# A change to a kernel

A Trainium2 kernel in raw Bass for eight cores. Each change is traced through the code before it is run; then its result is given, and at the end why.

## The inputs

From the reference program:

~~~python
kernel_name = 'mk_seq_postln_d1_jaxref_1024_0dbc5d'
def setup_inputs(seed: int = 0):
    np.random.seed(seed)
    _w = jnp.asarray
    def _L0_attn_setup():
        import jax, jax.numpy as jnp
        import numpy as np
        B, L, D, H = (4, 4096, 1024, 16)
        HD = D // H
        SCALE = 1.0 / np.sqrt(HD)
        key = jax.random.key(seed)
        ks = jax.random.split(key, 6)
        x = jax.random.normal(ks[0], (B, L, D), dtype=jnp.float32)
        Wqkv_w = jax.random.normal(ks[1], (3 * D, D), dtype=jnp.float32) * (1.0 / np.sqrt(D))
        Wqkv_b = jax.random.normal(ks[2], (3 * D,), dtype=jnp.float32) * 0.02
        out_w = jax.random.normal(ks[3], (D, D), dtype=jnp.float32) * (1.0 / np.sqrt(D))
        out_b = jax.random.normal(ks[4], (D,), dtype=jnp.float32) * 0.02
        gamma_raw = jax.random.uniform(ks[5], (H,), dtype=jnp.float32, minval=0.0, maxval=2.0)
        return {'x': x, 'Wqkv_w': Wqkv_w, 'Wqkv_b': Wqkv_b, 'out_w': out_w, 'out_b': out_b, 'gamma_raw': gamma_raw}
    _L0_attn_in = _L0_attn_setup()
    def _L0_ffn_setup():
        import jax, jax.numpy as jnp
        import numpy as np
        D_IN, D_HID = (1024, 4096)
        def _ternary(key, shape):
            return jax.random.randint(key, shape, -1, 2).astype(jnp.float32)
        def _tlin(x, w, s):
            return jnp.einsum('bsi,oi->bso', x, w) * s
        key = jax.random.key(seed)
        ks = jax.random.split(key, 12)
        inv = lambda fan: 1.0 / np.sqrt(fan).astype(np.float32)
        return {'x': jax.random.normal(ks[0], (4, 2048, D_IN), dtype=jnp.float32), 'w1_w': _ternary(ks[1], (D_HID, D_IN)), 'w1_s': jax.random.uniform(ks[2], (D_HID,), dtype=jnp.float32) * inv(D_IN), 'w2_w': _ternary(ks[3], (D_HID, D_IN)), 'w2_s': jax.random.uniform(ks[4], (D_HID,), dtype=jnp.float32) * inv(D_IN), 'h1_w': _ternary(ks[5], (D_HID, D_HID)), 'h1_s': jax.random.uniform(ks[6], (D_HID,), dtype=jnp.float32) * inv(D_HID), 'h2_w': _ternary(ks[7], (D_HID, D_HID)), 'h2_s': jax.random.uniform(ks[8], (D_HID,), dtype=jnp.float32) * inv(D_HID), 'w3_w': _ternary(ks[9], (D_IN, D_HID)), 'w3_s': jax.random.uniform(ks[10], (D_IN,), dtype=jnp.float32) * inv(D_HID)}
    _L0_ffn_in = _L0_ffn_setup()
    _d = {
        "L0_attn_x": _L0_attn_in["x"],
        "L0_attn_Wqkv_w": _L0_attn_in["Wqkv_w"],
        "L0_attn_Wqkv_b": _L0_attn_in["Wqkv_b"],
        "L0_attn_out_w": _L0_attn_in["out_w"],
        "L0_attn_out_b": _L0_attn_in["out_b"],
        "L0_attn_gamma_raw": _L0_attn_in["gamma_raw"],
        "L0_ffn_w1_w": _L0_ffn_in["w1_w"],
        "L0_ffn_w1_s": _L0_ffn_in["w1_s"],
        "L0_ffn_w2_w": _L0_ffn_in["w2_w"],
        "L0_ffn_w2_s": _L0_ffn_in["w2_s"],
        "L0_ffn_h1_w": _L0_ffn_in["h1_w"],
        "L0_ffn_h1_s": _L0_ffn_in["h1_s"],
        "L0_ffn_h2_w": _L0_ffn_in["h2_w"],
        "L0_ffn_h2_s": _L0_ffn_in["h2_s"],
        "L0_ffn_w3_w": _L0_ffn_in["w3_w"],
        "L0_ffn_w3_s": _L0_ffn_in["w3_s"],
    }
    _x0 = _d["L0_attn_x"]
    _d["L0_attn_x"] = jax.random.normal(jax.random.fold_in(jax.random.key(seed), 1), (8, 2048, 1024), dtype=_x0.dtype)
    del _x0
    return _d
~~~

## The kernel

This version passes the check below. Parts that the changes do not touch are left out, as marked.

~~~python
import numpy as np
from contextlib import ExitStack
import concourse.bass as bass
import concourse.mybir as mybir
from concourse.bass_utils import run_bass_kernel_spmd
F32 = mybir.dt.float32
BF16 = mybir.dt.bfloat16
AF = mybir.ActivationFunctionType
ALU = mybir.AluOpType
D = 1024
T = 2048
H = 16
TW = 512
NW = T // TW
NCORE = 8
NCH = T // 128
CF = {}
_o = 0
for _n, _w in (("qkb", 16), ("outb", 8), ("s1", 32), ("s2", 32), ("s1h", 32), ("s2h", 32), ("s3", 8),
               ("gam", 16), ("l0125", 1), ("eps", 1), ("emat", 128), ("tri", 128), ("t1m", 128), ("cvr", 64)):
    CF[_n] = (_o, _w)
    _o += _w
NCF = _o
LEAD = (0, 1, 1, 0)
FILLS = [[(2, 1, 2, 1)] * 4,
         [(2, 2, 2, 2), (2, 2, 2, 2), (3, 2, 2, 2), (2, 2, 2, 2)],
         [(2, 2, 2, 2), (2, 2, 2, 2), (3, 2, 2, 2), (2, 2, 2, 2)],
         [(2, 2, 2, 2), (2, 2, 2, 2), (3, 2, 2, 2), (3, 2, 2, 2)]]
PRE = 24
PRE_BANK = (3, 4, 7, 0, 1, 2, 5, 6)
def q_tiles(w):
    return [("qk", w, ot) for ot in range(8)]
def k_tiles(w):
    return [("qk", w, ot) for ot in range(8, 16)]
def v_tiles(w):
    return [("v", w, i) for i in (range(8) if w == 0 else (0, 2, 4, 6, 1, 3, 5, 7))]
WFROM = (6, 1)
def u_tiles(tb):
    return [("u", tb, ot, th, wi) for i in range(WFROM[tb]) for ot in (i, i + 16) for th in range(2) for wi in range(2)]
def pair_no(tb, i):
    return i - WFROM[0] if tb == 0 else 16 - WFROM[0] + i - WFROM[1]
WORDER = (1, 7, 6, 4, 5, 2, 3)
def made(tb, i, product, w):
    return 14 * pair_no(tb, i) + 2 * WORDER.index(product) + w + 1
B22, B11, T1, T4, T3, T7, T6 = range(7)
GROUPS = [("h1", m) for m in range(16)] + [("h2", m) for m in range(16)] + [("w3", m) for m in range(4)]
NG = len(GROUPS)
PLACE = {("h1", 0): (0, 1, 2, 3, 4, 5, 6), ("h2", 0): (7, 8, 2, 3, 4, 0, 1), ("w3", 0): (5, 6, 2, 3, 4, 7, 8),
         ("h1", 1): (2, 3, 4, 5, 6, 7, 8), ("h2", 1): (0, 1, 4, 5, 6, 2, 3), ("w3", 1): (7, 8, 4, 5, 6, 0, 1)}
ROWS_AT = {0: 0, 1: 2}
PLAIN = (0, 16, 32)
NEXT = {"h1": "h2", "h2": "w3"}
def prod(tb, g, k=0):
    return tb * (NG * 7 + len(PLAIN)) + g * 7 + sum(x < g for x in PLAIN) + k
def seven(tb, g):
    return tb * (NG - len(PLAIN)) + g - sum(x < g for x in PLAIN)
PAIR_A = {0: ((2, 7), (3, 8), (1, 9)), 1: ((8, 7), (9, 2), (1, 3))}
ROUND = (0, 4, 5, 6)
def unit_of(tb, g, role):
    if role in ("A11", "A12", "A21"):
        if g == 0 and role == "A21":
            return 10
        return PAIR_A[tb][("A11", "A12", "A21").index(role)][g % 2]
    if g == 0 and role == "A22":
        return 11
    return ROUND[(g + ("A22", "S5", "S2", "S1").index(role)) % 4]
def tile_order():
    tiles = v_tiles(0) + q_tiles(0) + k_tiles(0)
    first = []
    u0 = u_tiles(0)
    for w in range(NW):
        first.append(len(tiles))
        op = [("op", w - 1, oc) for oc in range(8)]
        stat = [("lm", w - 1), ("lq", w - 1)]
        if w == 0:
            tiles += v_tiles(1) + q_tiles(1) + k_tiles(1)
        elif w + 1 < NW:
            q = q_tiles(w + 1)
            v = v_tiles(w + 1)
            tiles += q[:1] + op + q[1:] + v[:2] + stat + v[2:] + k_tiles(w + 1)
        else:
            tiles += op + u0[:8] + stat + u0[8:24]
    after = len(tiles)
    u0 = u0[24:]
    tiles += u0[:4] + [("op", 3, oc) for oc in range(8)] + u0[4:16] + [("lm", 3), ("lq", 3)] + u0[16:]
    ends = [len(tiles)]
    u1 = u_tiles(1)
    tiles += u1[:8] + [("lm", 4), ("lq", 4), ("lm", 5), ("lq", 5)] + u1[8:]
    ends.append(len(tiles))
    tiles += [("lm", 6), ("lq", 6), ("lm", 7), ("lq", 7)]
    return tiles, first, after, ends
def panel_of(tile):
    tb, ot = tile[1:3]
    return tb * 32 + 2 * (ot % 16) + ot // 16
def build():
    nc = bass.Bass("TRN2", target_bir_lowering=False)
    def din(name, shape, dtype=F32):
        return nc.dram_tensor(name, list(shape), dtype, kind="ExternalInput").ap()
    xT = din("xT", (D, T))
    wT = din("wT", (D, 3 * D))
    vb = din("vb", (128, D))
    outT = din("outT", (D, D))
    w12 = din("w12", (32, 128, 2048))
    h1p = din("h1p", (32, 128, 4096))
    h2p = din("h2p", (32, 128, 4096))
    w3p = din("w3p", (8, 128, 4096))
    cfp = din("cfp", (128, NCF))
    cbp = din("cbp", (128, 256), BF16)
    yT = nc.dram_tensor("yT", [D, T], F32, kind="ExternalOutput").ap()
    x1d = nc.dram_tensor("x1d", [128, 16384], BF16, kind="Internal").ap()
    spd = nc.dram_tensor("spd", [4, 128, 15, 1024], BF16, kind="Internal").ap()
    TILES, STEP0, AFTER, ENDS = tile_order()
    NT = len(TILES)
    AT = {t: d for d, t in enumerate(TILES)}
    RING = (6, 7, 0, 1, 2, 3, 4, 5)
    def bank_of(d):
        if d < PRE:
            return PRE_BANK[d % 8]
        if d < AFTER:
            return d % 3
        if d < ENDS[0]:
            return RING[(d - ENDS[0]) % 8]
        if d < ENDS[1]:
            return RING[(d - ENDS[0]) % 8]
        return RING[d - ENDS[1]]
    BANK = [bank_of(d) for d in range(NT)]
    USE = []
    seen = [0] * 8
    UEND = []
    for d, b in enumerate(BANK):
        if d in ENDS:
            UEND.append(list(seen))
        USE.append(seen[b])
        seen[b] += 1
    PFIRST, PLAST = {}, {}
    for d, tl in enumerate(TILES):
        if tl[0] == "u":
            PFIRST.setdefault(panel_of(tl), d)
            PLAST[panel_of(tl)] = d
    PAIRS = [d for d in range(NT) if TILES[d][0] == "u" and TILES[d][4] == 1]
    PAIRNO = {d: j for j, d in enumerate(PAIRS)}
    with ExitStack() as ctx:
        e = ctx.enter_context
        R = e(nc.sbuf_tensor("R", [128, 65536], BF16))
        X1T = e(nc.sbuf_tensor("X1T", [128, 16384], BF16))
        PB = e(nc.sbuf_tensor("PB", [128, 16384], BF16))
        MB = e(nc.sbuf_tensor("MB", [128, 512], F32))
        VR = e(nc.sbuf_tensor("VR", [128, 512], F32))
        RS = e(nc.sbuf_tensor("RS", [128, 512], F32))
        TP = e(nc.sbuf_tensor("TP", [128, 1024], BF16))
        TMPA = e(nc.sbuf_tensor("TMPA", [128, 1024], F32))
        CFS = e(nc.sbuf_tensor("CFS", [128, NCF], F32))
        CBS = e(nc.sbuf_tensor("CBS", [128, 256], BF16))
        GROW = e(nc.sbuf_tensor("GROW", [128, 16], F32))
        LOGG = e(nc.sbuf_tensor("LOGG", [128, 16], F32))
        GCC = e(nc.sbuf_tensor("GCC", [128, 16], F32))
        PS = [e(nc.psum_tensor(f"PS{i}", [128, 512], F32)) for i in range(8)]
        def sem(name):
            return e(nc.semaphore(name))
        d_cf, d_cb, d_vb, d_xr, d_out = sem("d_cf"), sem("d_cb"), sem("d_vb"), sem("d_xr"), sem("d_out")
        d_ow, d_vw = [sem("d_ow0"), sem("d_ow1")], [sem("d_vw0"), sem("d_vw1")]
        d_xv = [sem(f"d_xv{i}") for i in range(8)]
        d_q = [sem(f"d_q{i}") for i in range(4)]
        d_k = [sem(f"d_k{i}") for i in range(4)]
        d_x1 = [sem(f"d_x1{i}") for i in range(2)]
        d_x = [None, None, sem("d_x2"), sem("d_x3")]
        d_wt = [sem(f"d_wt{i}") for i in range(4)]
        d_a = {role: [sem(f"d_{role}{i}") for i in range(2)] for role in ("A11", "A12", "A21", "A22")}
        d_xs, d_xu, d_res = sem("d_xs"), sem("d_xu"), sem("d_res")
        d_sp = [sem("d_sp0"), sem("d_sp1")]
        d_rl = [sem("d_rl0"), sem("d_rl1")]
        p_pr, p_w = sem("p_pr"), sem("p_w")
        d_u = {role: [sem(f"d_u{role}{i}") for i in range(2)] for role in ("A11", "A12", "A21", "A22")}
        v_tt, v_sw, v_w, v_g, s_w, s_si = sem("v_tt"), sem("v_sw"), sem("v_w"), sem("v_g"), sem("s_w"), sem("s_si")
        v_s, v_c, v_t, v_r, v_ac, v_q = (
            sem("v_s"), sem("v_c"), sem("v_t"), sem("v_r"), sem("v_ac"), sem("v_q"))
        s_c, s_g, s_q = sem("s_c"), sem("s_g"), sem("s_q")
        p_dn, p_sc, p_tr, p_y, p_kv = sem("p_dn"), sem("p_sc"), sem("p_tr"), sem("p_y"), sem("p_kv")
        ev = [sem(f"ev{i}") for i in range(8)]
        v_tab, v_qt, v_m, v_kw, v_sg, v_st = (
            sem("v_tab"), sem("v_qt"), sem("v_m"), sem("v_kw"), sem("v_sg"), sem("v_st"))
        v_sq, v_mrs, v_ap, v_nrm = sem("v_sq"), sem("v_mrs"), sem("v_ap"), sem("v_nrm")
        s_gate, s_tab, s_y, s_sb, s_rb, s_ln, s_rs = (
            sem("s_gate"), sem("s_tab"), sem("s_y"), sem("s_sb"), sem("s_rb"), sem("s_ln"), sem("s_rs"))
        def cf(name, i=0, n=None):
            o, w = CF[name]
            return CFS[:, o + i: o + i + (w if n is None else n)]
        IDENT = CBS[:, 0:128]
        ONESM = CBS[:, 128:256]
        Ra = R[:]
        R0a, R1a = Ra[:, 0:32768], Ra[:, 32768:65536]
        R0f, R1f = R0a.bitcast(F32), R1a.bitcast(F32)
        KT = PS[7][:].bitcast(BF16)
        SC = (PS[3], PS[4])
        YB, KVB = PS[5], PS[6]
        def qw(w, c, t0=0, n=512):
            o = (w % 2) * 12288 + c * 512 + t0
            return R0a[:, o:o + n]
        def kw(w, c, t0=0, n=512):
            o = (w % 2) * 12288 + 4096 + c * 512 + t0
            return R0a[:, o:o + n]
        def vw(w, tt, i0, n):
            o = (w % 2) * 12288 + 8192 + tt * 1024 + i0
            return R0a[:, o:o + n]
        def qtil(c, i0=0, n=1024):
            o = 24576 + (c % 2) * 1024 + i0
            return R0a[:, o:o + n]
        KTW = R0a[:, 26624:27648]
        def amat(g, i0=0, n=1024):
            o = 27648 + g * 1024 + i0
            return R0a[:, o:o + n]
        def sbt(c):
            o = 29696 + (c % 2) * 512
            return R0a[:, o:o + 512]
        SF = R0f[:, 15360:15872]
        GC = R0f[:, 15872:16384]
        def yw(w, c=0, n=512):
            o = (w % 2) * 4096 + c * 512
            return R1a[:, o:o + n]
        def r1(oc, n=512):
            return R1f[:, 4096 + oc * 512: 4096 + oc * 512 + n]
        def w2(c, o, n):
            return R1a[:, 16384 + c * 1024 + o: 16384 + c * 1024 + o + n]
        def qkwt(ot, c):
            o = (ot // 8) * 8192 + c * 1024 + (ot % 8) * 128
            return PB[:, o:o + 128]
        MSK = R1f[:, 12288:14336]
        DQ = R1f[:, 14336:15360]
        WUP = R1f[:, 15360:16384]
        def xs(slot, c, n=512):
            o = slot * 4096 + c * 512
            return X1T[:, o:o + n]
        Rf = Ra.bitcast(F32)
        ONESF = CFS[:, CF["tri"][0]:CF["tri"][0] + 128]
        def place(p, i0, n):
            if p < 7:
                return Ra[:, 0:57344].rearrange("p (i q) -> p i q", q=3584)[:, i0:i0 + n, p * 512:p * 512 + 512]
            return X1T[:, (p - 7) * 8192:(p - 6) * 8192].rearrange("p (i q) -> p i q", q=512)[:, i0:i0 + n, :]
        def opnd(kind, tb, o, i):
            p = PLACE[kind, tb][o]
            a = i * 3584 + p * 512
            return Ra[:, a:a + 512] if p < 7 else X1T[:, (p - 7) * 8192 + i * 512:(p - 7) * 8192 + i * 512 + 512]
        def unit(u, o=0, n=2048):
            if u < 8:
                return PB[:, u * 2048 + o:u * 2048 + o + n]
            return Ra[:, 57344 + (u - 8) * 2048 + o:57344 + (u - 8) * 2048 + o + n]
        def unit_f(u, j):
            a = 28672 + (u - 8) * 1024 + j * 512
            return Rf[:, a:a + 512]
        XU = (2, 3, 1, 0)
        def x1(tb, th, c):
            if tb == 0:
                return xs(th, c)
            q = th * 8 + c
            return unit(XU[q // 4], (q % 4) * 512, 512)
        def r2(n, oc):
            a = ((n % 2) * 8 + oc) * 1792 + ROWS_AT[(n - 4) // 2] * 256
            return Rf[:, a:a + 512]
        def ln_row(n, oc, m=512):
            return r1(oc, m) if n < 4 else r2(n, oc)
        def ln_b(n, oc, m=512):
            return xs(n, oc, m)
        def ln_q(n, oc, m=512):
            return yw(n, oc, m)
        def mean_of(n):
            return MB[:] if n < 4 else (unit_f(8, 0), unit_f(9, 1))[n % 2]
        def var_of(n):
            return VR[:] if n < 4 else (unit_f(8, 1), unit_f(10, 0))[n % 2]
        def rstd_of(n):
            return RS[:] if n < 4 else (unit_f(9, 0), unit_f(10, 1))[n % 2]
        ACC = (VR[:], RS[:])
        ACCQ = (unit_f(11, 0), unit_f(11, 1))
        SQ = TP[:].bitcast(F32)
        PBf = PB[:].bitcast(F32)
        SQS = (SQ, PBf[:, 1024:1536], PBf[:, 1536:2048], SQ)
        LAST_ROWS = ((6, 7), (6, 3), (7, 3), (7, 7))
        EB, CB, MC = TMPA[:, 0:512], TMPA[:, 512:1024], MB[:]
        rows = Ra[:, 0:57344].rearrange("p (i q) -> p i q", q=3584)
        WBASE = (PLACE["h1", 0][T1], PLACE["h1", 1][T1])
        def ublock(tb, i, role):
            u = 4 + (2 * i + (role[1] == "2")) % 4
            return unit(u).rearrange("p (w h k) -> p w h k", w=2, h=2)[:, :, int(role[2]) - 1, :]
        def wsum(tb, i, k):
            if k == 3:
                return ublock(tb, i, "A21")
            r = {1: 2 * (i % 2), 2: 4, 4: 6}[k]
            return rows[:, r:r + 2, (WBASE[tb] + 2) * 512:(WBASE[tb] + 3) * 512]
        def tsum(tb, j):
            if tb == 0:
                return unit((0, 1, 8, 9)[j - 1]).rearrange("p (c t) -> p c t", c=4)
            if j < 4:
                return rows[:, 10:14, (WBASE[1] + j - 1) * 512:(WBASE[1] + j) * 512]
            return rows[:, 14:16, WBASE[1] * 512:WBASE[1] * 512 + 1024]
        def tchunk(tb, j, c):
            if tb == 1 and j == 4:
                return tsum(tb, 4)[:, c // 2, (c % 2) * 512:(c % 2) * 512 + 512]
            return tsum(tb, j)[:, c, :]
        def xblock(tb, name):
            th, kh = int(name[2]) - 1, int(name[1]) - 1
            return xs(th, 4 * kh, 2048) if tb == 0 else unit(XU[2 * th + kh])
        def fbuf(tb, j):
            if j >= 10:
                return (TMPA[:, 0:512], TMPA[:, 512:1024], SQ)[j - 10]
            return Rf[:, j * 1792 + WBASE[tb] * 256:j * 1792 + WBASE[tb] * 256 + 512]
        M1, M7, U2 = (0, 1), (2, 3), (4, 5)
        CW = {("21", 0): 6, ("22", 0): 7, ("11", 0): 8, ("12", 0): 9, ("21", 1): 10, ("22", 1): 11, ("11", 1): 12}
        def wbanks(i, w):
            return PS[((4, 5), (0, 1))[(15 - i) % 2][w]][:], PS[(2, 6)[w]][:], PS[(3, 7)[w]][:]
        def wload(tb, i):
            n = sum(j % 2 == i % 2 for j in range(WFROM[tb], i + 1))
            return n if tb == 0 else n + sum(j % 2 == i % 2 for j in range(WFROM[0], 16))
        def wt_count(k):
            return k // 4 + 1 if k < 32 else WFROM[0] // 2 + (k - 32) // 4 + 1
        def staged(g):
            return TP[:] if g == 0 else unit(10 + g % 2, 0, 1024)
        def banks(G):
            return [PS[3 * (G % 2) + i][:] for i in range(3)]
        def gh(tb, g):
            return tb * 32 + g
        def ln_src(n, oc):
            return AT[("op", n, oc)]
        def tmpa(j):
            return TMPA[:, (j % 2) * 512:(j % 2) * 512 + 512]
        def evac(d):
            return ev[BANK[d]], USE[d] + 1
        yTr = yT.rearrange("(c p) t -> p c t", p=128)
        xTr = xT.rearrange("(c p) t -> p c t", p=128)
        wTr = wT.rearrange("(c p) o -> p c o", p=128)
        x1r = x1d.rearrange("p (w c t) -> p w c t", w=4, c=8)
        outTr = outT.rearrange("(c p) o -> p c o", p=128)
        block = e(nc.Block())
        @block.sync
        def _(q):
            q.dma_start(out=CFS[:], in_=cfp).then_inc(d_cf, 16)
            q.dma_start(out=CBS[:], in_=cbp).then_inc(d_cb, 16)
            q.wait_ge(d_xv[3], 32)
            q.dma_start(out=TMPA[:], in_=vb).then_inc(d_vb, 16)
            q.wait_ge(p_dn, PRE)
            for w in range(NW):
                for oc in range(8):
                    if w > 0:
                        q.wait_ge(v_nrm, 8 * (w - 1) + oc + 1)
                    q.dma_start(out=r1(oc), in_=xTr[:, oc, w * TW:(w + 1) * TW]).then_inc(d_xr, 16)
            for w in range(NW):
                q.wait_ge(v_nrm, 8 * (w + 1))
                q.dma_start(out=x1d[:, w * 4096:(w + 1) * 4096], in_=X1T[:, w * 4096:(w + 1) * 4096]).then_inc(d_xs, 16)
            def store_rows(n):
                for oc in range(8):
                    q.wait_ge(v_nrm, 8 * n + oc + 1)
                    q.dma_start(out=yTr[:, oc, (n - 4) * TW:(n - 3) * TW], in_=ln_row(n, oc)).then_inc(d_out, 16)
            q.wait_ge(d_xs, 64)
            for tb in range(2):
                for li, kind in enumerate(("h1", "h2")):
                    k = 2 * tb + li
                    for m in range(15):
                        q.wait_ge(s_g, 4 * gh(tb, 16 * li + m) + 2)
                        q.dma_start(out=spd[k, :, m, :], in_=staged(16 * li + m)).then_inc(d_sp[m % 2], 16)
                    q.wait_ge(d_sp[0], 16 * 8 * (k + 1))
                    q.wait_ge(d_sp[1], 16 * 7 * (k + 1))
                    for j, o in enumerate((T7, T6)):
                        q.wait_ge(p_pr, prod(tb, 16 * li + 15, j + 1))
                        q.dma_start(out=place(PLACE[NEXT[kind], tb][o], 0, 15),
                                    in_=spd[k, :, :, j * 512:(j + 1) * 512]).then_inc(d_rl[j], 16)
                for m in range(4):
                    if m > 0:
                        q.wait_ge(v_r, 16 * tb + 4 * m)
                    q.dma_start(out=unit(10).rearrange("p (w c t) -> p w c t", w=2, c=2),
                                in_=x1r[:, 2 * tb:2 * tb + 2, m::4, :]).then_inc(d_res, 16)
                if tb == 0:
                    for i, u in enumerate(XU):
                        q.wait_ge(p_pr, prod(0, 35, 1 if i == 3 else 0))
                        q.dma_start(out=unit(u), in_=x1d[:, 8192 + i * 2048:8192 + (i + 1) * 2048]).then_inc(d_xu, 16)
                store_rows(4 + 2 * tb)
                store_rows(5 + 2 * tb)
            q.wait_ge(d_out, 16 * 32)
        @block.gpsimd
        def _(g):
            def load_x(w):
                g.dma_start(out=X1T[:, w * 4096:(w + 1) * 4096].rearrange("p (c t) -> p c t", c=8),
                            in_=xTr[:, :, w * TW:(w + 1) * TW]).then_inc(d_x[w], 16)
            def load_w2(src, half, done):
                slot = R1a[:, 16384:24576].rearrange("p (c o) -> p c o", c=8)
                g.dma_start(out=slot[:, :, half * 512:half * 512 + 512], in_=src[:, :, half * 512:half * 512 + 512]
                            ).then_inc(done[half], 16)
            def panel(n):
                tb, j = n // 32, n % 32
                if j >= 4:
                    g.wait_ge(p_dn, PLAST[n - 4] + 1)
                elif tb == 0:
                    g.wait_ge(p_dn, AT[("qk", 3, 15)] + 1)
                else:
                    g.wait_ge(p_pr, prod(0, 35, 2 + j))
                    g.wait_ge(v_s, 5 * seven(1, 0))
                g.dma_start(out=unit(4 + n % 4), in_=w12[j // 2 + 16 * (j % 2)]).then_inc(d_wt[n % 4], 16)
            def pair_blocks(tb, i):
                for role, last in (("A21", 7), ("A11", 6), ("A22", 4), ("A12", 3)):
                    if i < 2:
                        g.wait_ge(p_pr, prod(0, 35, 4 + (role[1] == "2")))
                        g.wait_ge(v_s, 5 * seven(1, 0))
                    elif i - 2 < WFROM[tb]:
                        g.wait_ge(p_dn, PLAST[tb * 32 + 2 * (i - 2) + (role[1] == "2")] + 1)
                    else:
                        g.wait_ge(p_w, made(tb, i - 2, last, 1))
                    src = w12[i + (16 if role[1] == "2" else 0)].rearrange("p (w h k) -> p w h k", w=2, h=2)
                    g.dma_start(out=ublock(tb, i, role), in_=src[:, :, int(role[2]) - 1, :]).then_inc(d_u[role][i % 2], 16)
            def block_of(kind, m, role):
                src, step = {"h1": (h1p, 16), "h2": (h2p, 16), "w3": (w3p, 4)}[kind]
                return src[m + (step if role[1] == "2" else 0)][:, 0:2048] if role[2] == "1" else \
                    src[m + (step if role[1] == "2" else 0)][:, 2048:4096]
            def load_block(tb, i, role):
                kind, m = GROUPS[i]
                g.dma_start(out=unit(unit_of(tb, i, role)), in_=block_of(kind, m, role)).then_inc(d_a[role][i % 2], 16)
            wv = wTr[:, :, 2048:3072]
            for c in range(8):
                g.dma_start(out=xs(0, c), in_=xTr[:, c, 0:TW]).then_inc(d_xv[c], 16)
                g.dma_start(out=w2(c, 0, 1024), in_=wv[:, c, :]).then_inc(d_xv[c], 16)
            for i, done in ((0, d_q), (1, d_k)):
                for j in range(4):
                    o = i * 8192 + j * 2048
                    g.dma_start(out=PB[:, o:o + 2048].rearrange("p (c o) -> p c o", c=2),
                                in_=wTr[:, 2 * j:2 * j + 2, i * 1024:(i + 1) * 1024]).then_inc(done[j], 16)
            for j in range(2):
                g.dma_start(out=X1T[:, 4096 + j * 2048:4096 + (j + 1) * 2048].rearrange("p (c t) -> p c t", c=4),
                            in_=xTr[:, 4 * j:4 * j + 4, TW:2 * TW]).then_inc(d_x1[j], 16)
            load_x(2)
            for half in range(2):
                g.wait_ge(p_dn, AT[("v", 1, 6 + half)] + 1)
                load_w2(outTr, half, d_ow)
            load_x(3)
            for w in (2, 3):
                for half in range(2):
                    g.wait_ge(p_dn, AT[("op", w - 2, 3 + 4 * half)] + 1)
                    load_w2(wv, half, d_vw)
                for half in range(2):
                    g.wait_ge(p_dn, AT[("v", w, 6 + half)] + 1)
                    load_w2(outTr, half, d_ow)
            for tb in range(2):
                for i in range(16):
                    if i == 12:
                        if tb == 0:
                            g.wait_ge(v_m, 2 * NCH)
                            g.wait_ge(v_qt, NCH)
                            g.wait_ge(v_kw, NCH)
                        else:
                            g.wait_ge(v_nrm, 48)
                    if i < WFROM[tb]:
                        panel(tb * 32 + 2 * i)
                        panel(tb * 32 + 2 * i + 1)
                    else:
                        pair_blocks(tb, i)
                        if i >= 12:
                            load_block(tb, 0, ("A11", "A12", "A21", "A22")[i - 12])
                g.wait_ge(p_w, made(tb, 15, 3, 1))
                for role in ("A11", "A12", "A21"):
                    load_block(tb, 1, role)
                for i in range(1, NG):
                    if i > 1:
                        g.wait_ge(p_pr, prod(tb, i - 1))
                        for role in ("A11", "A12", "A21"):
                            load_block(tb, i, role)
                    g.wait_ge(p_pr, prod(tb, i - 1, 1))
                    load_block(tb, i, "A22")
        @block.tensor
        def _(t):
            def dense(d):
                tl = TILES[d]
                kind = tl[0]
                if kind == "u" and PFIRST[panel_of(tl)] == d:
                    k = panel_of(tl)
                    t.wait_ge(d_wt[k % 4], 16 * wt_count(k))
                if ENDS[0] <= d < ENDS[0] + 8 and BANK[d] < 6:
                    t.wait_ge(v_r, 12 if BANK[d] < 3 else 16)
                if d >= ENDS[1] and BANK[d] < 6:
                    t.wait_ge(v_r, 16 + 12)
                if USE[d] > 0:
                    t.wait_ge(ev[BANK[d]], USE[d])
                bank = PS[BANK[d]][:]
                if kind == "qk":
                    w, ot = tl[1], tl[2]
                    if ot == 0 and w >= 2:
                        t.wait_ge(d_x[w], 16)
                    for c in range(8):
                        mm = t.matmul(bank, qkwt(ot, c), xs(w, c), start=(c == 0), stop=(c == 7))
                elif kind == "v":
                    w, tt, ih = tl[1], tl[2] // 2, tl[2] % 2
                    if tl[2] < 2 and w >= 2:
                        t.wait_ge(d_vw[tl[2]], 16 * (w - 1))
                    for c in range(8):
                        if tl[2] == 0 and w == 1 and c % 4 == 0:
                            t.wait_ge(d_x1[c // 4], 16)
                        mm = t.matmul(bank, xs(w, c)[:, tt * 128:tt * 128 + 128], w2(c, ih * 512, 512),
                                      start=(c == 0), stop=(c == 7))
                elif kind == "op":
                    w, oc = tl[1], tl[2]
                    if oc == 0:
                        t.wait_ge(s_y, 8 * (w + 1))
                    if oc % 4 == 0 and w < 3:
                        t.wait_ge(d_ow[oc // 4], 16 * (w + 1))
                    for c in range(8):
                        mm = t.matmul(bank, w2(c, oc * 128, 128), yw(w, c), start=(c == 0), stop=(c == 7))
                elif kind in ("lm", "lq") and tl[1] >= 4:
                    n = tl[1]
                    t.wait_ge(v_ac if kind == "lm" else v_q, 26 if n == 6 else 14 * ((n - 4) // 2) + 13 + n % 2)
                    mm = t.matmul(bank, ONESF, (ACC if kind == "lm" else ACCQ)[n % 2], start=True, stop=True)
                elif kind in ("lm", "lq"):
                    n = tl[1]
                    t.wait_ge(s_rb, 8 * n + 8)
                    for c in range(8):
                        mm = t.matmul(bank, ONESM, ln_b(n, c) if kind == "lm" else ln_q(n, c),
                                      start=(c == 0), stop=(c == 7))
                else:
                    tb, ot, th, wi = tl[1:]
                    if tb == 0 and ot == 0 and th == 0 and wi == 0:
# ... lines 514 to 521 left out
            def scores(c, g):
                w, cl = c // 4, c % 4
                if 2 * c + g > 0:
                    t.wait_ge(v_m, 2 * c + g)
                for i in range(4):
                    for p0 in (0, 64):
                        mm = t.matmul(SC[p0 // 64][:, i * 128:i * 128 + 128],
                                      kw(w, 4 * g + i, cl * 128, 128)[p0:p0 + 64, :],
                                      qw(w, 4 * g + i, cl * 128, 128)[p0:p0 + 64, :],
                                      start=True, stop=True, tile_position=(p0, 0))
                mm.then_inc(p_sc, 1)
            def ktrans(c):
                if c == 0:
                    t.wait_ge(d_cb, 16)
                    for i in range(4, 8):
                        t.wait_ge(*evac(AT[("qk", 0, 8 + i)]))
                else:
                    t.wait_ge(v_kw, c)
                for pr in range(8):
                    mm = t.transpose(KT[:, pr * 128:pr * 128 + 128], kw(c // 4, pr, (c % 4) * 128, 128), IDENT)
                mm.then_inc(p_tr, 1)
# ... lines 543 to 563 left out
            def kvout(c):
                w, cl = c // 4, c % 4
                t.wait_ge(v_kw, c + 1)
                if c > 0:
                    t.wait_ge(v_st, c)
                for pr in range(8):
                    for p0 in (0, 64):
                        mm = t.matmul(KVB[p0:p0 + 64, pr * 64:pr * 64 + 64], KTW[:, pr * 128 + p0:pr * 128 + p0 + 64],
                                      vw(w, cl, pr * 128 + p0, 64), start=True, stop=True, tile_position=(0, p0))
                mm.then_inc(p_kv, 1)
# ... lines 574 to 593 left out
            def pair(tb, i):
                n = pair_no(tb, i)
                for k in WORDER:
                    for w in range(2):
                        L, B, X = wbanks(i, w)
                        bank = {1: L, 7: B, 6: L, 4: B, 5: L, 2: X, 3: L}[k]
                        if i == WFROM[tb] and k in (1, 7, 2) or i == WFROM[tb] + 1 and k == 1:
                            b = {1: ((4, 5), (0, 1))[(15 - i) % 2], 7: (2, 6), 2: (3, 7)}[k][w]
                            t.wait_ge(ev[b], UEND[tb][b])
# ... lines 603 to 629 left out
            def banks_free(tb, g):
                if g < 2:
                    n = pair_no(tb, 14 + g)
                    t.wait_ge(v_w, 6 * pair_no(tb, 15) + (2, 6)[g])
                    t.wait_ge(s_si, 4 * n + 4)
                    t.wait_ge(v_g, 4 * n + 4)
                elif GROUPS[g - 2][0] == "w3":
                    t.wait_ge(v_r, 16 * tb + 4 * (g - 33))
                else:
                    t.wait_ge(s_g, 4 * (gh(tb, g) - 1))
            def products(tb, g):
                kind, m = GROUPS[g]
                n = seven(tb, g)
                Y, W, X = banks(g)
# ... lines 644 to 667 left out
            def plain(tb, g):
                kind, m = GROUPS[g]
                hh = gh(tb, g)
                Y, W, X = banks(g)
                Z = PS[6][:]
# ... lines 673 to 692 left out
            def last_products():
# ... lines 694 to 696 left out
                Y, W, X = banks(g)
                banks_free(tb, g)
                for k, (bank, role, o) in enumerate(((Y, "S5", B22), (W, "S2", B11), (Y, "A22", T4), (X, "S1", T1),
# ... lines 700 to 711 left out
                    else:
                        dense(AT[("lm", 6)])
                        t.wait_ge(v_c, 5 * n + 4)
                        t.wait_ge(v_s, 5 * n + 5)
# ... lines 716 to 719 left out
                    mm.then_inc(p_pr, 1)
                for tile in (("lq", 6), ("lm", 7), ("lq", 7)):
                    dense(AT[tile])
            def group(tb, g):
                if g in PLAIN:
                    plain(tb, g)
                else:
                    products(tb, g)
# ... lines 728 to 762 left out
            for d in range(AFTER, ENDS[0]):
                dense(d)
            for i in range(WFROM[0], 16):
                pair(0, i)
            for g in range(NG):
                group(0, g)
            for d in range(ENDS[0], ENDS[1]):
                dense(d)
            for i in range(WFROM[1], 16):
                pair(1, i)
            for g in range(NG - 1):
# ... lines 774 to 776 left out
        def _(v):
            def dense_out(d):
# ... lines 779 to 792 left out
                elif kind == "op":
# ... lines 794 to 797 left out
                    v.scalar_tensor_tensor(r1(oc), bank, cf("outb", oc, 1), r1(oc), ALU.add, ALU.add
                                           ).then_inc(done, 1)
                elif kind == "lm":
                    n = tl[1]
                    v.wait_ge(p_dn, d + 1)
# ... lines 803 to 806 left out
                    v.tensor_mul(var_of(n), mean_of(n), mean_of(n)).then_inc(v_sq, 1)
                elif kind == "lq":
                    n = tl[1]
                    v.wait_ge(p_dn, d + 1)
# ... lines 811 to 820 left out
            def sum_s5(tb, g):
                v.wait_ge(d_a["A11"][g % 2], 16 * (18 * tb + g // 2 + 1))
                v.wait_ge(d_a["A12"][g % 2], 16 * (18 * tb + g // 2 + 1))
                if g > 0:
                    v.wait_ge(p_pr, prod(tb, g - 1, 2))
                v.tensor_tensor(unit(unit_of(tb, g, "S5")), unit(unit_of(tb, g, "A11")), unit(unit_of(tb, g, "A12")),
                                ALU.add).then_inc(v_s, 1)
            def sum_s2(tb, g):
                v.wait_ge(d_a["A21"][g % 2], 16 * (18 * tb + g // 2 + 1))
                v.wait_ge(d_a["A22"][g % 2], 16 * (18 * tb + g // 2 + 1))
                if g > 0:
                    v.wait_ge(p_pr, prod(tb, g - 1, 3))
                v.tensor_tensor(unit(unit_of(tb, g, "S2")), unit(unit_of(tb, g, "A21")), unit(unit_of(tb, g, "A22")),
                                ALU.add).then_inc(v_s, 1)
            def sum_s1(tb, g):
                if g > 0:
                    v.wait_ge(p_pr, prod(tb, g - 1, 6 if g - 1 in PLAIN else 4))
                v.tensor_tensor(unit(unit_of(tb, g, "S1")), unit(unit_of(tb, g, "A11")), unit(unit_of(tb, g, "A22")),
                                ALU.add).then_inc(v_s, 1)
            def differences(tb, g):
                a12, a21 = unit(unit_of(tb, g, "A12")), unit(unit_of(tb, g, "A21"))
                v.tensor_tensor(a12, unit(unit_of(tb, g, "A22")), a12, ALU.subtract).then_inc(v_s, 1)
                v.tensor_tensor(a21, unit(unit_of(tb, g, "A11")), a21, ALU.subtract).then_inc(v_s, 1)
            def sum_t1(tb, g):
                p = PLACE[GROUPS[g][0], tb]
                if g == 0:
                    v.wait_ge(v_g, 4 * pair_no(tb, 15) + 4)
                else:
                    v.wait_ge(s_g, 4 * gh(tb, g))
                v.tensor_tensor(place(p[T1], 0, 8), place(p[B11], 0, 8), place(p[B22], 0, 8), ALU.add)
                v.tensor_tensor(place(p[T1], 8, 8), place(p[B11], 8, 8), place(p[B22], 8, 8), ALU.add).then_inc(v_t, 1)
            def diff_t4(tb, g):
                p = PLACE[GROUPS[g][0], tb]
                if g > 0:
                    v.wait_ge(d_rl[0], 16 * (2 * tb + g // 16))
                v.tensor_tensor(place(p[T4], 0, 8), place(p[B11], 0, 8), place(p[T7], 0, 8), ALU.subtract)
                v.tensor_tensor(place(p[T4], 8, 8), place(p[B11], 8, 8), place(p[T7], 8, 8), ALU.subtract
                                ).then_inc(v_t, 1)
            def diff_t3(tb, g):
                p = PLACE[GROUPS[g][0], tb]
                if g > 0:
                    v.wait_ge(d_rl[1], 16 * (2 * tb + g // 16))
                v.tensor_tensor(place(p[T3], 0, 8), place(p[B22], 0, 8), place(p[T6], 0, 8), ALU.subtract)
                v.tensor_tensor(place(p[T3], 8, 8), place(p[B22], 8, 8), place(p[T6], 8, 8), ALU.subtract
                                ).then_inc(v_t, 1)
            def sum_t7(tb, g):
                p = PLACE[GROUPS[g][0], tb]
                v.wait_ge(p_pr, prod(tb, g, 6))
                v.wait_ge(v_t, 15 * tb + 5 * (g // 16) + 2)
                v.tensor_tensor(place(p[T7], 0, 8), place(p[T7], 0, 8), place(p[B22], 0, 8), ALU.add)
                v.tensor_tensor(place(p[T7], 8, 8), place(p[T7], 8, 8), place(p[B22], 8, 8), ALU.add).then_inc(v_t, 1)
            def sum_t6(tb, g):
                p = PLACE[GROUPS[g][0], tb]
                v.wait_ge(p_pr, prod(tb, g, 8))
                v.wait_ge(v_t, 15 * tb + 5 * (g // 16) + 3)
                v.tensor_tensor(place(p[T6], 0, 8), place(p[B11], 0, 8), place(p[T6], 0, 8), ALU.add)
                v.tensor_tensor(place(p[T6], 8, 8), place(p[B11], 8, 8), place(p[T6], 8, 8), ALU.add).then_inc(v_t, 1)
            def row_of(tb, m, k):
                return ((4 + 2 * tb, m + 4), (5 + 2 * tb, m), (4 + 2 * tb, m), (5 + 2 * tb, m + 4))[k]
# ... lines 880 to 894 left out
            def squares(tb, m, k):
                n, oc = row_of(tb, m, k)
                if m == 0 and k < 2:
                    return
                done = 14 * tb + (4 * m + k - 2)
                v.wait_ge(s_q, 16 * tb + 4 * m + k + 1)
                if done - 14 * tb >= 2:
                    v.wait_ge(v_q, done - 1)
                v.tensor_tensor(ACCQ[n % 2], ACCQ[n % 2], SQ, ALU.add).then_inc(v_q, 1)
            def plain_out(tb, g):
                kind, m = GROUPS[g]
                Y, W, X = banks(g)
# ... lines 907 to 925 left out
            def combos(tb, g):
                kind, m = GROUPS[g]
                n = seven(tb, g)
                Y, W, X = banks(g)
# ... lines 930 to 973 left out
            def group_out(tb, g):
                if g in PLAIN:
                    plain_out(tb, g)
                else:
                    combos(tb, g)
            def last_row(j, row, src, first):
                n, oc = row
                o = ((n % 2) * 2 + (oc >= 4)) * 512
                if j == 0:
                    v.wait_ge(d_res, 16 * 8)
                v.scalar_tensor_tensor(r2(n, oc), src, cf("s3", oc, 1), unit(10, o, 512), ALU.mult, ALU.add
                                       ).then_inc(v_r, 1)
                v.wait_ge(v_r, 16 + 12 + j + 1)
                v.wait_ge(v_ac, 14 + first)
                v.tensor_tensor(ACC[n % 2], ACC[n % 2], r2(n, oc), ALU.add).then_inc(v_ac, 1)
            def last_square(j, n, first):
                v.wait_ge(s_q, 16 + 12 + j + 1)
                v.wait_ge(v_q, 14 + first)
                v.tensor_tensor(ACCQ[n % 2], ACCQ[n % 2], SQS[j], ALU.add).then_inc(v_q, 1)
            def centre(n, a, b):
                v.wait_ge(*evac(AT[("lm", n)]))
                v.wait_ge(s_q, 32 if n == 7 else 30)
                for oc in range(a, b):
                    v.tensor_sub(ln_row(n, oc), ln_row(n, oc), mean_of(n)).then_inc(v_ap, 1)
            def scale_rows(n):
                v.wait_ge(s_rs, n + 1)
                for oc in range(8):
                    v.wait_ge(v_ap, 8 * n + oc + 1)
                    v.tensor_mul(ln_row(n, oc), ln_row(n, oc), rstd_of(n)).then_inc(v_nrm, 1)
            def last_out():
# ... lines 1004 to 1006 left out
                Y, W, X = banks(g)
# ... lines 1008 to 1027 left out
                last_row(2, LAST_ROWS[2], EB, 10)
                dense_out(AT[("lm", 6)])
                last_square(2, 7, 10)
                centre(6, 0, 3)
                v.wait_ge(p_pr, prod(tb, g, 7))
                v.tensor_tensor(W, MC, W, ALU.subtract).then_inc(v_c, 1)
                dense_out(AT[("lq", 6)])
                v.wait_ge(v_c, k7 + 5)
                last_row(3, LAST_ROWS[3], W, 13)
                centre(6, 3, 8)
                last_square(3, 7, 13)
                dense_out(AT[("lm", 7)])
                dense_out(AT[("lq", 7)])
                scale_rows(6)
                centre(7, 0, 8)
                scale_rows(7)
            def mean_rstd(n):
                v.wait_ge(s_rs, n + 1)
                v.tensor_mul(mean_of(n), mean_of(n), rstd_of(n)).then_inc(v_mrs, 1)
            def apply(n, a, b):
                for oc in range(a, b):
                    v.tensor_mul(ln_row(n, oc), ln_row(n, oc), rstd_of(n)).then_inc(v_ap, 1)
                v.wait_ge(v_mrs, n + 1)
                for oc in range(a, b):
                    v.wait_ge(v_ap, 8 * n + oc + 1)
                    v.tensor_sub(xs(n, oc) if n < 4 else ln_row(n, oc), ln_row(n, oc), mean_of(n)).then_inc(v_nrm, 1)
            def qscale(c):
                w, cl = c // 4, c % 4
                if cl == 0 and w == 0:
                    v.wait_ge(s_tab, 2)
                if cl == 0:
                    for ot in (1, 3, 5, 7) if w == 0 else (5, 6, 7):
                        v.wait_ge(*evac(AT[("qk", w, ot)]))
                if c >= 2:
                    v.wait_ge(p_y, 2 * c - 2)
                src = R0a[:, (w % 2) * 12288:(w % 2) * 12288 + 4096].rearrange("p (c t) -> p c t", c=8)
                v.tensor_tensor(qtil(c).rearrange("p (c t) -> p c t", c=8), src[:, :, cl * 128:cl * 128 + 128],
                                DQ.rearrange("p (c t) -> p c t", c=8), ALU.mult).then_inc(v_qt, 1)
            def mask(c, g):
                v.wait_ge(p_sc, 2 * c + g + 1)
                v.tensor_tensor(amat(g, 0, 512), SC[0][:], MSK[:, g * 1024:g * 1024 + 512], ALU.mult)
                v.tensor_tensor(amat(g, 512, 512), SC[1][:], MSK[:, g * 1024 + 512:g * 1024 + 1024], ALU.mult
                                ).then_inc(v_m, 1)
            def kscale(c):
                v.wait_ge(p_tr, c + 1)
                if c > 0:
                    v.wait_ge(p_kv, c)
                v.tensor_tensor(KTW[:, 0:512], KT[:, 0:512], WUP[:, 0:512], ALU.mult)
                v.tensor_tensor(KTW[:, 512:1024], KT[:, 512:1024], WUP[:, 512:1024], ALU.mult).then_inc(v_kw, 1)
            def state_decay(c):
                if c > 0:
                    v.wait_ge(v_st, c)
                v.wait_ge(s_sb, c + 1)
                v.tensor_mul(SF, SF, GC).then_inc(v_sg, 1)
            def state_add(c):
                v.wait_ge(p_kv, c + 1)
                v.wait_ge(v_sg, c + 1)
                v.tensor_tensor(SF, SF, KVB[:], ALU.add).then_inc(v_st, 1)
# ... lines 1086 to 1159 left out
            def weight_sums(tb, i):
                n = pair_no(tb, i)
                for role in ("A21", "A22", "A11"):
                    v.wait_ge(d_u[role][i % 2], 16 * wload(tb, i))
                if i >= WFROM[tb] + 2:
                    v.wait_ge(p_w, made(tb, i - 2, 5, 1))
                a11, a21 = ublock(tb, i, "A11"), ublock(tb, i, "A21")
                v.tensor_tensor(wsum(tb, i, 1), a21, ublock(tb, i, "A22"), ALU.add).then_inc(v_sw, 1)
                v.wait_ge(v_sw, 4 * n + 1)
                v.tensor_tensor(a21, a11, a21, ALU.subtract).then_inc(v_sw, 1)
                if i > WFROM[tb]:
                    v.wait_ge(p_w, made(tb, i - 1, 6, 1))
                v.tensor_tensor(wsum(tb, i, 2), wsum(tb, i, 1), a11, ALU.subtract).then_inc(v_sw, 1)
            def weight_sum_4(tb, i):
                n = pair_no(tb, i)
                v.wait_ge(d_u["A12"][i % 2], 16 * wload(tb, i))
                v.wait_ge(v_sw, 4 * n + 3)
                if i > WFROM[tb]:
                    v.wait_ge(p_w, made(tb, i - 1, 3, 1))
                v.tensor_tensor(wsum(tb, i, 4), ublock(tb, i, "A12"), wsum(tb, i, 2), ALU.subtract).then_inc(v_sw, 1)
            def combine(tb, i, c, w):
                n = pair_no(tb, i)
                L, B, X = wbanks(i, w)
                product, copy, at, bank = {"21": (4, U2, 5, B), "22": (5, M7, 3, L), "11": (2, M1, 1, X)}[c]
                v.wait_ge(p_w, made(tb, i, product, w))
                v.wait_ge(s_w, 6 * n + at + w)
                if n > 0:
                    v.wait_ge(v_g, 4 * (n - 1) + 3)
                v.tensor_tensor(fbuf(tb, CW[c, w]), bank, fbuf(tb, copy[w]), ALU.add).then_inc(v_w, 1)
# ... lines 1189 to 1202 left out
            def pair_out(tb, i, todo):
                if i > WFROM[tb]:
                    u_out(tb, i - 1, "12")
                weight_sum_4(tb, i)
# ... lines 1207 to 1223 left out
            def u_stage(tb, first, last, todo):
                stat = AT[("lq", 3 if tb == 0 else 5)]
                for d in range(first, last):
                    tl = TILES[d]
                    if tl == ("u", tb, WFROM[tb] + 15, 0, 1):
                        weight_sums(tb, WFROM[tb])
                    dense_out(d)
                    if d == first + 3:
                        x1_sums(tb)
                    if tl[0] == "u" and tl[4] == 1 and d >= stat + 4:
# ... lines 1234 to 1237 left out
                        todo = todo[2:]
                for i in range(WFROM[tb], 16):
                    pair_out(tb, i, todo[:tb + 1])
                    todo = todo[tb + 1:]
# ... lines 1242 to 1249 left out
        def _(s):
# ... lines 1251 to 1274 left out
            def stat_src(n, k):
                s.wait_ge(*evac(ln_src(n, 2 * k)))
                s.wait_ge(*evac(ln_src(n, 2 * k + 1)))
                s.copy(ln_b(n, 2 * k, 1024), ln_row(n, 2 * k, 1024)).then_inc(s_rb, 1)
                s.wait_ge(p_dn, AT[("op", n, 7)] + 1)
                s.activation(ln_q(n, 2 * k, 1024), ln_row(n, 2 * k, 1024), AF.Square).then_inc(s_rb, 1)
            def rstd(n):
                s.wait_ge(*evac(AT[("lq", n)]))
                s.activation(var_of(n), var_of(n), AF.Ln, bias=cf("eps")).then_inc(s_ln, 1)
                s.wait_ge(s_ln, n + 1)
                s.activation(rstd_of(n), var_of(n), AF.Exp, scale=-0.5).then_inc(s_rs, 1)
            def square_row(tb, m, k):
                n, oc = ((4 + 2 * tb, m + 4), (5 + 2 * tb, m), (4 + 2 * tb, m), (5 + 2 * tb, m + 4))[k]
                s.wait_ge(v_r, 16 * tb + 4 * m + k + 1)
                if m == 0 and k < 2:
                    dst = ACCQ[n % 2]
                else:
                    dst = SQ
                    done = 14 * tb + 4 * m + k - 2
                    if done > 0:
                        s.wait_ge(v_q, done)
                s.activation(dst, r2(n, oc), AF.Square).then_inc(s_q, 1)
# ... lines 1297 to 1319 left out
            def group_copies(tb, g):
# ... lines 1321 to 1323 left out
                Y, W, X = banks(g)
# ... lines 1325 to 1340 left out
            def last_out():
# ... lines 1342 to 1344 left out
                Y, W, X = banks(g)
# ... lines 1346 to 1359 left out
            def group_out(tb, g):
                kind, m = GROUPS[g]
                Y, W, X = banks(g)
# ... lines 1363 to 1373 left out
            def y_store(c, g):
                w, cl = c // 4, c % 4
                s.wait_ge(p_y, 2 * c + g + 1)
                dst = yw(w, 4 * g, 2048).rearrange("p (c t) -> p c t", c=4)[:, :, cl * 128:cl * 128 + 128]
                s.copy(dst, YB[:].rearrange("p (c t) -> p c t", c=4)).then_inc(s_y, 1)
            def state_cast(c):
                s.wait_ge(v_st, c + 1)
                s.copy(sbt(c + 1), SF).then_inc(s_sb, 1)
            def pair_out(tb, i):
                n = pair_no(tb, i)
                for k, (product, buf) in enumerate(((1, M1), (7, M7), (6, U2))):
                    for w in range(2):
                        L, B, X = wbanks(i, w)
# ... lines 1387 to 1450 left out
            for d in range(AFTER, ENDS[0]):
                dense_out(d)
                tl = TILES[d]
                if tl == ("op", 3, 7):
                    todo = 0
                elif tl[0] == "lq":
                    rstd(3)
                elif todo < 4 and tl[0] == "u" and tl[4] == 0:
                    stat_src(3, todo)
                    todo += 1
            for i in range(WFROM[0], 16):
                pair_out(0, i)
            for g in range(NG):
                group_out(0, g)
            for d in range(ENDS[0], ENDS[1]):
                dense_out(d)
                if TILES[d] == ("lq", 5):
                    rstd(4)
                    rstd(5)
            for i in range(WFROM[1], 16):
                pair_out(1, i)
            for g in range(NG - 1):
# ... lines 1473 to 1475 left out
def _panels(w):
    O, I = w.shape
    no, ni = O // 128, I // 128
    return np.ascontiguousarray(w.reshape(no, 128, ni, 128).transpose(0, 3, 2, 1)).reshape(no, 128, I)
def _colvec(v):
    return np.ascontiguousarray(v.reshape(-1, 128).T)
# ... lines 1482 to 1522 left out
~~~

## The check

Each version is built for the chip and then run in the instruction-level simulator with its race detector on. The run must end, and the outputs must be finite and agree with the reference within bounds. A version can fail by a data race, a semaphore race, a deadlock, NaN or inf, wrong values, a read of memory that it has not written, or a refusal by the build. The simulator fills memory that was never written with NaN and refuses most reads of bytes that still belong to an earlier tile. The race detector takes semaphore waits and drains, with what follows from them, as order. Queue order serves between TensorE's matmuls and transposes, except in the row-tile case below; on another engine it does not order a compute instruction's write after an earlier compute instruction's read, whatever the distance. It also counts as data races, when nothing orders them, two engines on one PSUM bank and 32-partition quadrant, reads included; two matmuls from different row tiles of one tiling mode into one bank and quadrant; and two Pool instructions in which different Q7 cores both read or both write the same 16 partitions, the cores being counted from each operand's start partition. A wait on an engine's compute instruction covers its earlier compute instructions. Most reads of SBUF or PSUM bytes last written under another tensor's name are refused, padding included.

## Change 1, to the kernel above

~~~diff
--- before.py
+++ after.py
@@ -34,7 +34,7 @@
     return [("qk", w, ot) for ot in range(8, 16)]
 def v_tiles(w):
     return [("v", w, i) for i in (range(8) if w == 0 else (0, 2, 4, 6, 1, 3, 5, 7))]
-WFROM = (6, 1)
+WFROM = (5, 1)
 def u_tiles(tb):
     return [("u", tb, ot, th, wi) for i in range(WFROM[tb]) for ot in (i, i + 16) for th in range(2) for wi in range(2)]
 def pair_no(tb, i):
@@ -82,7 +82,7 @@
             tiles += op + u0[:8] + stat + u0[8:24]
     after = len(tiles)
     u0 = u0[24:]
-    tiles += u0[:4] + [("op", 3, oc) for oc in range(8)] + u0[4:16] + [("lm", 3), ("lq", 3)] + u0[16:]
+    tiles += u0[:4] + [("op", 3, oc) for oc in range(8)] + u0[4:12] + [("lm", 3), ("lq", 3)] + u0[12:]
     ends = [len(tiles)]
     u1 = u_tiles(1)
     tiles += u1[:8] + [("lm", 4), ("lq", 4), ("lm", 5), ("lq", 5)] + u1[8:]
~~~

### Trace

1. Hunks.
 - Hunk 1: `WFROM` goes from `(6, 1)` to `(5, 1)`. It touches `u_tiles(0)`, `pair_no`, `made`, `panel` and `pair_blocks` on Pool, `wload`, `wt_count`, the pair loops on each engine, `UEND`, and `weight_sums`' trigger tile. Memory: units 4 to 7 of `PB`, and the PSUM banks of the u tiles. Semaphores: `d_wt`, `d_u`, `p_w`, `v_sw`.
 - Hunk 2: in `tile_order`, the tiles between op 3 and lm 3 change from `u0[4:16]` to `u0[4:12]`, and the rest from `u0[16:]` to `u0[12:]`.

2. Tile counts. `u_tiles(0)` has 5·2·4 = 40 tiles instead of 48. The first 24 (i = 0, 1, 2) are used in steps 2 and 3 as before. The remaining 16, with 8 op and 2 stat tiles, give ENDS[0] − AFTER = 26, formerly 34. Do the banks move? `RING[(d - ENDS[0]) % 8]` at d = AFTER takes −26 % 8 = 6, and −34 % 8 = 6 as well, so it is bank 4 both times. `USE` and `UEND` are recounted from the list. The banks close here.

3. Statistics of window 3 on ScalarE. Can lm 3 wait for ever on `s_rb` ≥ 32? `stat_src(3, todo)` runs on tiles with `tl[4] == 0` after op 7. `u0[4:12]` holds four such tiles (4, 6, 8, 10), so todo reaches 4 and the eight increments are issued before lm 3. `todo < 4 and tl[0] == "u" and tl[4] == 0` closes it exactly.

4. VectorE trigger. `tl == ("u", tb, WFROM[tb] + 15, 0, 1)` is now ot = 20, which exists (i = 4, ot = i + 16), at index 37 of 40, in the last four tiles. `weight_sums(0, 5)` is therefore issued. After lq 3, only d = stat + 4 satisfies `tl[4] == 1 and d >= stat + 4`, so one trip takes two todo entries, where three trips did. Eleven pairs can take one each: 13 places in all, formerly 16. What the list holds, and what lines 1242 to 1249 do with a remainder, is left out, so this stays open.

5. Pool blocks at the new boundary. For i = 5, `ublock` uses 4 + (10 + 0 or 1) % 4, units 6 and 7. The wait is `PLAST[tb * 32 + 2 * (i - 2) + ...]`, panels 6 and 7, which sat in units 6 and 7. For i = 6: units 4 and 5, panels 8 and 9. For i = 7: `made(0, 5, ...)`, the pair that used 6 and 7. Each reuse is ordered.

6. `d_u` counts. `wload(0, 5)` = 1 and `wload(0, 15)` = 6. For tb = 1, odd i add 6 and even i add 5, from `range(WFROM[0], 16)`. Those are the odd and even loads of the 11 pairs of tb 0, so the expression follows the change.

7. `d_wt` counts. Each `panel(n)` adds 16 to `d_wt[n % 4]`. Formerly panels 0 to 11 gave three loads on every semaphore, and `WFROM[0] // 2` = 3 was the carried count. Now panels 0 to 9 are loaded: `d_wt[0]` gets 0, 4, 8 (48), `d_wt[1]` gets 1, 5, 9 (48), and the other two get 32. In tb 0, `wt_count(8)` = 8 // 4 + 1 = 3, wait 48, is right.
 For tb = 1 the panels are 32 and 33. Their loads bring `d_wt[0]` and `d_wt[1]` from 48 to 64. `wt_count(32)` = 5 // 2 + 0 + 1 = 3, so TensorE waits for 48, not 64. `wt_count(33)` is 3 as well. Formerly the value was 4.

8. Does another wait cover that load? `panel(32)` is issued after `p_pr` ≥ `prod(0, 35, 2)` and writes `unit(4)` by DMA, incrementing only `d_wt[0]`. TensorE's first tile of tb 1, d = ENDS[0], is on bank 6, so the printed `v_r` wait is skipped and `ev[6]` only covers the bank. `d_xu` covers the x1 units 0 to 3, loaded on another queue. Lines 514 to 521 are left out; their printed opening condition is for tb = 0, and the count meant for panel loads is the printed `wt_count`. The 48 on `d_wt[0]` was reached by panel 8, long before. TensorE can therefore read unit 4 while the DMA writes it. The Trainium skill's DMA page says data has landed only once the full increment has arrived, and the full increment here is 64. The same holds for panel 33 and unit 5.

9. Other boundary items. `made` and `pair_no(1, 1)` = 11 follow `WFROM`. Pair 5 takes (15 − 5) % 2 = 0, banks 4 and 5, and its waits use `UEND`. The bodies of `pair` and `combine`'s consumers are partly left out, without a sign of a fixed 6.

10. Weighing. The surest fault is step 7: the floor of 5 // 2 loses one load on `d_wt[0]` and `d_wt[1]`, so the wait is stale on every schedule and the DMA write of units 4 and 5 is unordered with the matmul reads. Wrong values could follow, but the unordered accesses would be met first. The open todo remainder of step 4 ranks lower. The forecast is a data race on `PB`.

Verdict before the run: it fails with a data race (chance of passing: 4 in 100).

### Result

The version failed with a data race.

~~~text
RaceCondition: Single-core race (core 0)
READ(PB) without proper synchronization with prior op WRITE(PB) that updates d_wt0 to 64, but this READ only waited on d_wt0 >= 48. The prior op is SDMA packets on SWDGE queue 0 (qPoolDynamic) engines 0,1,2,3,4,5,6,7,8,9,10,11,12,13,14,15 (#236 on engine 0).
Prior Instruction I-724 :  PL DMACopy out=[dt.bfloat16@PB_set+8192:[[16384, 128], [1, 2048]]] in=[dt.float32@w12_set:[[2048, 128], [1, 2048]]] queue=qPoolDynamic mode=Copy oob_is_err=True cce_op=AluOpType.bypass single_packet=False ant_dge_precooked=False  update:S[d_wt0]+=16
Current Instruction I-9507 :  PE Matmult out=[dt.float32@PS6_set:[[512, 128], [1, 512]]] in=[dt.bfloat16@PB_set+4096:[[16384, 128], [1, 512]], dt.bfloat16@PB_set+8192:[[16384, 128], [1, 128]]] start_tensor_calc=True stop_tensor_calc=False tile_size=(128, 128) tile_position=(0, 0) 
~~~

## Trying a fix

Steps 7 and 8 found this fault. I-724 is the load of panel 32 into unit 4, PB+8192, raising d_wt0 to 64; I-9507 is its first matmul on PS6, waiting for 48 through `WFROM[0] // 2`. Panel 33 has the same shortfall on `d_wt[1]`, while residues 2 and 3 carry only two loads.

~~~diff
--- before.py
+++ after.py
@@ -311,5 +311,5 @@
             return n if tb == 0 else n + sum(j % 2 == i % 2 for j in range(WFROM[0], 16))
         def wt_count(k):
-            return k // 4 + 1 if k < 32 else WFROM[0] // 2 + (k - 32) // 4 + 1
+            return k // 4 + 1 if k < 32 else (2 * WFROM[0] + 3 - k % 4) // 4 + (k - 32) // 4 + 1
         def staged(g):
             return TP[:] if g == 0 else unit(10 + g % 2, 0, 1024)
~~~

The carried count becomes 13 // 4 = 3 for panel 32 and 12 // 4 = 3 for panel 33, so both waits ask for 64, which their own loads supply; no wait can exceed the total. The panels of tb 0 keep their counts. The remaining risk is the shortened `todo` schedule of step 4: 13 places instead of 16, with the list left out. An entry left over or issued too late could show as a second fault. Chance of passing: 77 in 100.

The patched version passed the check.

The run confirms the new count: 3 carried loads, so a wait of 64 for panels 32 and 33; the patched version was not run on a chip. The patch cures the fault with one changed line and gives up no overlap beyond the wait for those two loads, which the matmuls need, and no part of the change. The todo doubt in the forecast did not show as a fault. The printed code shows no other place to mend.

## Why change 1 failed

Where no other wait covers a load, the wait on its semaphore must ask for at least the count that this load brings, and the Trainium skill's DMA page says data has landed only at the full increment. Before the change the twelve panels of tb 0 put three loads on each of the four `d_wt` semaphores, so the carried count `WFROM[0] // 2` was exact. Ten panels no longer divide evenly over them.

A chip could be harmed too (not run): the matmul may read old bytes as weights.

The trace in hindsight. The forecast of a data race on PB was right, and step 7 decided it. Step 8 relied partly on lines 514 to 521, which are left out; the run bears it out. One detail of step 2 is false: `tile_order` puts the first 24 u tiles all in its pass w = 3 (`u0[:8]` and `u0[8:24]`), none in w = 2; the bank arithmetic does not rest on it. The doubt left in step 4 about todo (13 places, formerly 16) is settled for the check: the patched version differs only in `wt_count` and keeps that count. Step 9 rested partly on left-out bodies; the same pass bears it out.

To carry over. When a loop bound that feeds round-robin loads over four semaphores changes, recount the increments on each semaphore: a closed form such as `WFROM[0] // 2` was exact for all four only while the panels divided evenly.
